# A change to a kernel

A Trainium2 kernel in raw Bass for eight cores. Each change is traced through the code before it is run; then its result is given, and at the end why.

## The inputs

From the reference program:

~~~python
kernel_name = 'mk_seq_preln_d1_jaxref_1024_4ed132'
~~~

The reference program's inputs, by name, type and shape, before any split over the cores:

~~~text
L0_attn_x: float32 [8, 2048, 1024]
L0_attn_wq: float32 [16, 64, 64]
L0_attn_wk: float32 [16, 64, 64]
L0_attn_wv: float32 [16, 64, 64]
L0_attn_w1: float32 [1024, 1024]
L0_attn_w2: float32 [1024, 1024]
L0_attn_gn_scale: float32 [1024]
L0_attn_gn_bias: float32 [1024]
L0_ffn_router_w: float32 [1024, 8]
L0_ffn_w1: float32 [8, 1024, 1024]
L0_ffn_w2: float32 [8, 1024, 1024]
L0_ffn_shared_gate_up: float32 [1024, 2048]
L0_ffn_shared_down: float32 [1024, 1024]
L0_ffn_shared_gate_w: float32 [1024, 1]
~~~

## The kernel

This version passes the check below. Parts that the changes do not touch are left out, as marked.

~~~python
import contextlib
import numpy as np
import ml_dtypes
import concourse.bass as bass
import concourse.mybir as mybir
from concourse.bass_utils import run_bass_kernel_spmd
F32 = mybir.dt.float32
BF16 = mybir.dt.bfloat16
I32 = mybir.dt.int32
AF = mybir.ActivationFunctionType
ALU = mybir.AluOpType
AXX = mybir.AxisListType.X
D = 1024
T = 2048
NH = 16
NE = 8
NT = 16
NG = 8
GT = 256
NX = 10
EPS = 1e-5
CENTER = 1024
EB = 5
CAP = 128 * EB
PAD = CAP
NSB = 256
OVC = 3
ENGINES = ("tensor", "vector", "scalar", "gpsimd", "sync")
class Tok:
    __slots__ = ("sem", "value")
    def __init__(self, sem, value):
        self.sem = sem
        self.value = value
def flat(ws):
    for w in ws:
        if w is None:
            continue
        if isinstance(w, Tok):
            yield w
        else:
            yield from flat(w)
class Prog:
    def __init__(self, nc, stack):
        self.nc = nc
        self.stack = stack
        self.main = {e: [] for e in ENGINES}
        self.rest = {e: [] for e in ENGINES}
        self.queue = self.main
        self.eng_sem = {e: self.sem("m_" + e) for e in ENGINES}
        self.count = {e: 0 for e in ENGINES}
        self.seen = {e: {} for e in ENGINES}
        self.dma_total = {}
    def sem(self, name):
        return self.stack.enter_context(self.nc.semaphore(name))
    def _waits(self, eng, ws):
        best = {}
        for w in flat(ws):
            if w.value > best.get(w.sem.name, (None, 0))[1]:
                best[w.sem.name] = (w.sem, w.value)
        out = []
        seen = self.seen[eng]
        for name, (sem, value) in best.items():
            if seen.get(name, 0) < value:
                seen[name] = value
                out.append((sem, value))
        return out
    def raw(self, eng, fn, *ws):
        need = self._waits(eng, ws)
        def go(e):
            for sem, value in need:
                e.wait_ge(sem, value)
            return fn(e)
        self.queue[eng].append(go)
    def op(self, eng, fn, *ws):
        sem = self.eng_sem[eng]
        self.count[eng] += 1
        self.raw(eng, lambda e: fn(e).then_inc(sem, 1), *ws)
        return Tok(sem, self.count[eng])
    def now(self, *engs):
        return [Tok(self.eng_sem[e], self.count[e]) for e in engs if self.count[e]]
    def dma(self, eng, sem, fn, *ws):
        total = self.dma_total.get(sem.name, 0) + 16
        self.dma_total[sem.name] = total
        self.raw(eng, lambda e: fn(e).then_inc(sem, 16), *ws)
        return Tok(sem, total)
class Banks:
    def __init__(self, banks):
        self.banks = banks
        self.toks = [None] * len(banks)
        self.i = 0
    def take(self):
        k = self.i % len(self.banks)
        self.i += 1
        tok = self.toks[k]
        assert tok != "held"
        self.toks[k] = "held"
        return k, self.banks[k], tok
    def done(self, k, tok):
        self.toks[k] = tok
def merged(*lists):
    keyed = []
    for n, steps in enumerate(lists):
        for i, s in enumerate(steps):
            keyed.append(((i + 0.5) / len(steps), n, i, s))
    keyed.sort(key=lambda x: x[:3])
    for x in keyed:
        x[3]()
def _gammas():
    lin = np.linspace(np.log(1.0 / 512.0), np.log(1.0 / 32.0), NH)
    return 1.0 - np.exp(lin)
def build():
    nc = bass.Bass("TRN2", target_bir_lowering=False)
    st = contextlib.ExitStack()
    def din(name, shape, dt=F32):
        return nc.dram_tensor(name, shape, dt, kind="ExternalInput").ap()
# ... lines 116 to 137 left out
    dout = nc.dram_tensor("out", [T + PAD, D], F32, kind="ExternalOutput").ap()
    dx2r = nc.dram_tensor("x2rd", [T + PAD, D], BF16).ap()
    dwb = nc.dram_tensor("wbd", [NE, 128, 16384], BF16).ap()
    dmeta = nc.dram_tensor("metad", [128 * NSB, 2], I32).ap()
    NPL = EB * NE + 4 * OVC * NE
    base = 16512
    END = 212832
    o = [0]
    def al(name, shape, dt, off=None):
        size = int(np.prod(shape[1:])) * (2 if dt == BF16 else 4)
        if off is None:
            off = o[0]
            o[0] += (size + 31) // 32 * 32
        return nc.alloc_sbuf_tensor_at(name, shape, dt, offset=base + off)
# ... lines 152 to 162 left out
    pos = al("pos", [128, 64], I32)
    meta = al("meta", [128, 2 * EB * NE], I32)
# ... lines 165 to 205 left out
    wdn = al("wdn_sb", [128, 8192], BF16)
    x2T = [al(f"x2T{i}", [128, 8 * GT], BF16) for i in range(2)]
    sgu = al("sgu", [128, 8 * GT], BF16)
# ... lines 209 to 218 left out
    xs = [al(f"xs{i}", [128, 1024], BF16, c1 + 2048 * i) for i in range(5)]
    c1 += 10240
    c3 = Z3 + 65536
    xst = [al("xst0", [128, 8 * CAP], BF16, c1), al("xst1", [128, 8 * CAP], BF16, c3)]
# ... lines 223 to 228 left out
    psum = [st.enter_context(nc.psum_tensor(f"P{k}", [128, 512], F32)) for k in range(8)]
    def as_bf(b):
        return b[:, :].bitcast(BF16)
# ... lines 232 to 241 left out
    s_sct = p.sem("s_sct")
    s_meta = p.sem("s_meta")
# ... lines 244 to 246 left out
    K = {}
    def load_x(t):
        K["x", t] = p.dma("sync", s_xr[t % NX], lambda e: e.dma_start(
            out=xr[t % NX][:, :], in_=dx[128 * t:128 * t + 128, :]), K.get(("out", t - NX)),
            [K[n] for n in ("abd0", "abd1", "vbd0", "vbd1")] if t >= 4 else None)
# ... lines 252 to 261 left out
    def cast_rows(dst, src):
        return lambda e: e.dma_start(out=dst[:, :].rearrange("p (k f) -> p k f", k=8),
                                     in_=src.rearrange("(k p) f -> p k f", p=128))
# ... lines 265 to 279 left out
    metad = dmeta[:, :].rearrange("(p b) c -> p b c", p=128)
    k_pad = p.dma("sync", s_w["pad"], lambda e: e.dma_start(out=metad[:, 0:NPL, :], in_=padv), k_m0)
    ex1v = ext1[:, :].rearrange("p (t c) -> p t c", c=2)
    ex2v = ext2[:, :].rearrange("p (t c) -> p t c", c=2)
    k_id = [p.op("gpsimd", lambda e, v=v: e.iota(
        v[:, :, 0:1].rearrange("p t c -> p (t c)"), pattern=[[128, 16]], base=0,
        channel_multiplier=1)) for v in (ex1v, ex2v)]
# ... lines 287 to 289 left out
        kb, bank, w = rot.take()
        def amm(e, hb_=hb_, bank=bank):
            for s in range(4):
                for o_ in range(2):
                    n = 2 * (4 * hb_ + s) + o_
                    last = e.matmul(bank[:, 128 * s + 64 * o_:128 * s + 64 * o_ + 64],
                                    wq_st[:, 128 * n:128 * n + 128],
                                    wk_st[:, 64 * n:64 * n + 64], start=True, stop=True,
                                    skip_group_check=True)
            return last
# ... lines 300 to 305 left out
    def stats(src, i, k_src):
        sv = stt[:, 12 * i:12 * i + 12]
        v = mv[:, 4 * i:4 * i + 4]
        a = [p.op("vector", lambda e, h=h: e.bn_stats(sv[:, 6 * h:6 * h + 6],
                                                     src[:, 512 * h:512 * h + 512]),
                  k_src, K.get(("mvfree", i))) for h in range(2)]
        k = p.op("vector", lambda e: e.bn_aggr(v[:, 0:2], sv), a)
        k = p.op("vector", lambda e: e.tensor_scalar(v[:, 1:2], v[:, 1:2], EPS, None, ALU.add), k)
        k = p.op("gpsimd", lambda e: e.tensor_tensor(v[:, 2:3], v[:, 1:2], mhalf[:, 0:1], ALU.pow),
                 k, k_mh)
        return k, v
    def shift(v, k):
        return p.op("vector", lambda e: e.scalar_tensor_tensor(
            v[:, 3:4], v[:, 0:1], -1.0, v[:, 2:3], ALU.mult, ALU.mult), k)
    def center():
        k = p.op("vector", lambda e: e.reduce_sum(
            wsm[:, 0:8], wv_st[:, :].rearrange("p (c f) -> p c f", c=8), axis=AXX), k_wst[3])
        k = p.op("vector", lambda e: e.tensor_scalar(
            wsm[:, 0:8], wsm[:, 0:8], 1.0 / 64, None, ALU.mult), k)
        for h in range(2):
            r = slice(64 * h, 64 * h + 64)
            k_vbd.append(p.op("vector", lambda e, h=h, r=r: e.tensor_tensor(
                v_bd[r, :].rearrange("p (c f) -> p c f", c=8)[:, :, 64 * h:64 * h + 64],
                wv_st[r, :].rearrange("p (c f) -> p c f", c=8)[:, :, 64 * h:64 * h + 64],
                wsm[r, 0:8].unsqueeze(2).broadcast_to([64, 8, 64]), ALU.subtract), k, k_z))
            K[f"vbd{h}"] = k_vbd[-1]
    def t0_steps(g):
        steps = []
        par = g % 2
        for i in range(2):
            t = 2 * g + i
            def s_a(t=t, i=i):
                if t + 2 < NT and ("x", t + 2) not in K:
                    load_x(t + 2)
                K["st1", t] = stats(xr[t % NX], t % 2, K["x", t])
            def s_b(t=t, i=i):
                k, v = K["st1", t]
                k = shift(v, k)
                K["ln1", t] = p.op("scalar", lambda e: e.activation(
                    xn[t % 4][:, :], xr[t % NX][:, :], AF.Identity, bias=v[:, 3:4], scale=v[:, 2:3]),
                    k, K.get(("U", t - 4)))
                K["mvfree", t % 2] = K["ln1", t]
            def s_c(t=t, i=i):
                kb, bank, w = rot.take()
                bv = as_bf(bank)
                def tr(e):
                    for k in range(8):
                        last = e.transpose(bv[:, 128 * k:128 * k + 128],
                                           xn[t % 4][:, 128 * k:128 * k + 128], eye[:, :])
                    return last
                k = p.op("tensor", tr, K["ln1", t], w, k_wst[0])
                K["xnt", t] = p.op("scalar", lambda e: e.copy(
                    xnt[par][:, :].rearrange("p (k s) -> p k s", k=8)[:, :, 128 * i:128 * i + 128],
                    bv.rearrange("p (k s) -> p k s", k=8)), k, K.get(("xntfree", g - 2)))
                rot.done(kb, K["xnt", t])
            steps += [s_a, s_b, s_c]
        return steps
    def t1_steps(g):
        par = g % 2
        steps = []
        xv = xnt[par]
        def kx():
            return [K["xnt", 2 * g + i] for i in range(2)]
        def q(m):
            kb, bank, w = rot.take()
            def f(e):
                for j in range(2):
                    c = 2 * m + j
                    last = e.matmul(bank[:, GT * j:GT * j + GT], a_bd[:, 128 * c:128 * c + 128],
                                    xv[:, GT * c:GT * c + GT], start=True, stop=True,
                                    skip_group_check=True)
                return last
            k = p.op("tensor", f, kx(), k_abd, w)
            K["q", g, m] = p.op("scalar", lambda e: e.copy(
                qt[:, 2 * GT * m:2 * GT * m + 2 * GT], bank[:, :]), k, K.get(("qfree", g - 1)))
            rot.done(kb, K["q", g, m])
        def gt(m):
            kb, bank, w = rot.take()
            def f(e):
                for j in range(2):
                    mm = 2 * m + j
                    for k in range(8):
                        last = e.matmul(bank[:, GT * j:GT * j + GT],
                                        w1a[:, 1024 * k + 128 * mm:1024 * k + 128 * mm + 128],
                                        xv[:, GT * k:GT * k + GT], start=(k == 0), stop=(k == 7),
                                        skip_group_check=True)
                return last
            K["gmm", g] = k = p.op("tensor", f, kx(), k_w1a, w)
            K["gate", g, m] = p.op("scalar", lambda e: e.activation(
                gate[par][:, 2 * GT * m:2 * GT * m + 2 * GT], bank[:, :], AF.Silu), k,
                K.get(("omfree", g - 2)))
            rot.done(kb, K["gate", g, m])
        def v(t, i, h):
            kb, bank, w = rot.take()
            def f(e):
                for s in range(4):
                    c = 4 * h + s
                    last = e.matmul(bank[:, 128 * s:128 * s + 128],
                                    xv[:, GT * c + 128 * i:GT * c + 128 * i + 128],
                                    v_bd[:, 128 * c:128 * c + 128], start=True, stop=True,
                                    skip_group_check=True)
                return last
            k = p.op("tensor", f, K["xnt", t], k_vbd, w)
            K["v", t, h] = p.op("vector", lambda e: e.tensor_tensor(
                vt[t % 2][:, 512 * h:512 * h + 512].rearrange("p (n f) -> p n f", f=64),
                bank[:, :].rearrange("p (n f) -> p n f", f=64),
                vtab[:, 16 * t + 8 * h:16 * t + 8 * h + 8].unsqueeze(2).broadcast_to([128, 8, 64]),
                ALU.mult), k, k_con, K.get(("I", t - 2)), K.get(("U", t - 2)))
            rot.done(kb, K["v", t, h])
        def sc(t, i, h):
            ka, bA, wa = rot.take()
            kb, bB, wb = rot.take()
            def f(e):
                for s in range(4):
                    c = 4 * h + s
                    sl = slice(GT * c + 128 * i, GT * c + 128 * i + 128)
                    e.matmul(bA[:, 128 * s:128 * s + 128], xv[0:64, sl], qt[0:64, sl],
                             start=True, stop=True, skip_group_check=True)
                    last = e.matmul(bB[:, 128 * s:128 * s + 128], xv[64:128, sl], qt[64:128, sl],
                                    start=True, stop=True, skip_group_check=True)
                return last
            k = p.op("tensor", f, K["xnt", t], [K["q", g, 2 * h + s] for s in range(2)], wa, wb)
            K["S", t] = k
            dst = pb[(2 * t + h) % 4]
            triv = tri[:, :].unsqueeze(1).broadcast_to([128, 4, 128])
            kk = []
            for n, (kn, b) in enumerate(((ka, bA), (kb, bB))):
                kk.append(p.op("vector", lambda e, n=n, b=b: e.tensor_tensor(
                    dst[:, 512 * n:512 * n + 512].rearrange("p (s f) -> p s f", s=4),
                    b[:, :].rearrange("p (s f) -> p s f", s=4), triv, ALU.mult),
                    k, k_con, K.get(("Ih", 2 * t + h - 4))))
                rot.done(kn, kk[-1])
            K["P", t, h] = kk
        def intra(t, i, h):
            kb, b, w = rot.take()
            src = pb[(2 * t + h) % 4]
            def f(e):
                if t > 0:
                    for s in range(4):
                        c = 4 * h + s
                        e.matmul(b[:, 128 * s:128 * s + 128], sbd[t % 2][:, 128 * c:128 * c + 128],
                                 qt[:, GT * c + 128 * i:GT * c + 128 * i + 128],
                                 start=(s == 0), stop=False, skip_group_check=True)
                for s in range(4):
                    c = 4 * h + s
                    e.matmul(b[0:64, 128 * s:128 * s + 128], vt[t % 2][:, 128 * c:128 * c + 64],
                             src[:, 128 * s:128 * s + 128], start=(t == 0 and s == 0),
                             stop=(s == 3), skip_group_check=True)
                    last = e.matmul(b[64:128, 128 * s:128 * s + 128],
                                    vt[t % 2][:, 128 * c + 64:128 * c + 128],
                                    src[:, 512 + 128 * s:512 + 128 * s + 128],
                                    start=(t == 0 and s == 0), stop=(s == 3), skip_group_check=True)
                return last
            k = p.op("tensor", f, K["P", t, h], K["v", t, h], w, K.get(("sbd", t)),
                     [K["q", g, 2 * h + s] for s in range(2)])
            K["Ih", 2 * t + h] = k
# ... lines 462 to 469 left out
        def upd(t, i):
            if t == NT - 1:
                K["U", t] = None
                return
            def f(e):
                for c in range(8):
                    e.matmul(psum[0][0:64, 64 * c:64 * c + 64], xn[t % 4][:, 128 * c:128 * c + 64],
                             vt[t % 2][:, 128 * c:128 * c + 64], start=(t == 0 and c == 0),
                             stop=True, skip_group_check=True)
                    last = e.matmul(psum[0][64:128, 64 * c:64 * c + 64],
                                    xn[t % 4][:, 128 * c + 64:128 * c + 128],
                                    vt[t % 2][:, 128 * c + 64:128 * c + 128],
                                    start=(t == 0 and c == 0), stop=True, skip_group_check=True)
                return last
            k = p.op("tensor", f, K["v", t, 0], K["v", t, 1], K.get(("sbd", t)), K["ln1", t])
            K["U", t] = k
            dst = sbd[(t + 1) % 2]
# ... lines 487 to 490 left out
        def gnst(t, i):
            kb, bank, w = rot.take()
            def f(e):
                for c in range(8):
                    last = e.matmul(bank[:, 2 * c:2 * c + 2], sq[t % 2][:, 128 * c:128 * c + 128],
                                    sel[:, :], start=True, stop=True, skip_group_check=True)
                return last
            k = p.op("tensor", f, [K["sq", t, h] for h in range(2)], k_con, w)
            K["gst", t] = k
            K["qfree", g] = K["xntfree", g] = k
# ... lines 501 to 504 left out
            K["rs", t] = p.op("gpsimd", lambda e: e.tensor_tensor(
                rstd[:, 32 * par + 16 * i:32 * par + 16 * i + 16], gtmp[:, 16 * i:16 * i + 16],
                mhalf[:, 0:16], ALU.pow), k, k_mh, K.get(("turn", g - 2)))
            K["rstd", g, i] = K["rs", t]
        for m in range(4):
            steps.append(lambda m=m: q(m))
        for i in range(2):
            t = 2 * g + i
            steps.append(lambda t=t, i=i: v(t, i, 0))
            steps.append(lambda t=t, i=i: sc(t, i, 0))
            steps.append(lambda t=t, i=i: v(t, i, 1))
            steps.append(lambda t=t, i=i: sc(t, i, 1))
            steps.append(lambda i=i: gt(2 * i))
            steps.append(lambda t=t, i=i: intra(t, i, 0))
            steps.append(lambda t=t, i=i: upd(t, i))
            steps.append(lambda t=t, i=i: intra(t, i, 1))
            steps.append(lambda i=i: gt(2 * i + 1))
            steps.append(lambda t=t, i=i: gnst(t, i))
        return steps
    def t2_steps(g):
        par = g % 2
        steps = []
        def turn():
            kb, bank, w = rot.take()
            bv = as_bf(bank)
            def f(e):
                for i in range(2):
                    q = 32 * par + 16 * i
                    last = e.transpose(bv[0:16, 128 * i:128 * i + 128], rstd[:, q:q + 16], eye[:, :])
                return last
            k = p.op("tensor", f, [K["rstd", g, i] for i in range(2)], w)
            K["turn", g] = k
            K["rstdt", g] = p.op("scalar", lambda e: e.copy(rstdt[:, :], bv[0:16, 0:GT]), k,
                                 K.get(("bc", g - 1)))
            rot.done(kb, K["rstdt", g])
        def bc(m):
            kb, bank, w = rot.take()
            def f(e):
                for j in range(2):
                    c = 2 * m + j
                    last = e.matmul(bank[:, GT * j:GT * j + GT], selb[:, 128 * c:128 * c + 128],
                                    rstdt[:, :], start=True, stop=True, skip_group_check=True)
                return last
            kp = p.op("tensor", f, K["rstdt", g], k_con, w)
            K["bc", g] = kp
            for j in range(2):
                c = 2 * m + j
                k = p.op("vector", lambda e, c=c, j=j: e.scalar_tensor_tensor(
                    ub[:, :], ret[par][:, GT * c:GT * c + GT], gns[:, c:c + 1],
                    bank[:, GT * j:GT * j + GT], ALU.mult, ALU.mult), kp,
                    [K["ret", 2 * g + i, c // 4] for i in range(2)], K.get("u"))
                K["u"] = K["om", g, c] = p.op("vector", lambda e, c=c: e.scalar_tensor_tensor(
# ... lines 557 to 560 left out
        def om(t, i, h):
            kb, bank, w = rot.take()
            def f(e):
                for k in range(8):
                    last = e.matmul(bank[:, :], gate[par][:, GT * k + 128 * i:GT * k + 128 * i + 128],
                                    w2a[:, 1024 * k + 512 * h:1024 * k + 512 * h + 512],
                                    start=(k == 0), stop=(k == 7))
                return last
            k = p.op("tensor", f, [K["om", g, c] for c in range(8)], K["w2a"], w)
            K["omfree", g] = k
            x = xr[t % NX]
# ... lines 572 to 575 left out
        def ln2a(t):
            K["st2", t] = stats(xr[t % NX], 2 + t % 2, [K["x1", t, 0], K["x1", t, 1]])
        def ln2b(t):
            k, v = K["st2", t]
            k = shift(v, k)
            K["ln2", t] = p.op("scalar", lambda e: e.activation(
                x2t_[t % 2][:, :], xr[t % NX][:, :], AF.Identity, bias=v[:, 3:4], scale=v[:, 2:3]),
                k, K.get(("x2o", t - 2)), K.get(("x2tr", t - 2)))
            K["mvfree", 2 + t % 2] = K["ln2", t]
            K["x2o", t] = p.dma("sync", s_x2o[t % 2], lambda e: e.dma_start(
                out=dx2r[128 * t:128 * t + 128, :], in_=x2t_[t % 2][:, :]), K["ln2", t])
        def tr2(t, i):
            kb, bank, w = rot.take()
            bv = as_bf(bank)
            def tr(e):
                for k in range(8):
                    last = e.transpose(bv[:, 128 * k:128 * k + 128],
                                       x2t_[t % 2][:, 128 * k:128 * k + 128], eye[:, :])
                return last
            k = p.op("tensor", tr, K["ln2", t], w)
            K["x2tr", t] = k
            K["x2T", t] = p.op("scalar", lambda e: e.copy(
# ... lines 598 to 600 left out
        def rt(t, i):
            kb, bank, w = rot.take()
            def f(e):
                for k in range(8):
                    last = e.matmul(bank[:, 0:9], x2T[par][:, GT * k + 128 * i:GT * k + 128 * i + 128],
                                    rout[:, 9 * k:9 * k + 9], start=(k == 0), stop=(k == 7))
                return last
            k = p.op("tensor", f, K["x2T", t], k_rout, w)
            K["lg", t] = p.op("vector", lambda e: e.tensor_copy(
                lg[:, 9 * t:9 * t + 9], bank[:, 0:9]), k)
            rot.done(kb, K["lg", t])
        steps += [lambda: None, turn]
        for m in range(4):
            steps.append(lambda m=m: bc(m))
        t = 2 * g
        steps += [lambda: om(t, 0, 0), lambda: om(t, 0, 1), lambda: ln2a(t),
                  lambda: om(t + 1, 1, 0), lambda: ln2b(t), lambda: om(t + 1, 1, 1),
                  lambda: ln2a(t + 1), lambda: tr2(t, 0), lambda: ln2b(t + 1),
                  lambda: rt(t, 0), lambda: tr2(t + 1, 1), lambda: rt(t + 1, 1)]
        return steps
    lg3 = lg[:, :].rearrange("p (t c) -> p t c", c=9)
    def r_steps(g):
        S = []
        def vec(fn, *ws):
            K["r"] = p.op("vector", fn, K.get("r"), *ws)
            return K["r"]
        def b2(x):
            return x[:, 0:2].unsqueeze(2).broadcast_to([128, 2, 8])
        def v3(x):
            return x[:, :].rearrange("p (t c) -> p t c", c=8)
        tk = [K["lg", 2 * g + i] for i in range(2)]
        l2_ = lg3[:, 2 * g:2 * g + 2, 0:8]
        d_, ex, o1, o2, tm, rk = R16
        mx, c1_, m2, c2_, sm, tp = R2
        rank8, basT, gapT = (rcon[:, 16 * i:16 * i + 16] for i in range(3))
        w1v = ex1v.bitcast(F32)[:, 2 * g:2 * g + 2, 1:2].rearrange("p t c -> p (t c)")
        w2v = ex2v.bitcast(F32)[:, 2 * g:2 * g + 2, 1:2].rearrange("p t c -> p (t c)")
        def first():
            vec(lambda e: e.tensor_reduce(mx[:, :], l2_, AXX, ALU.max), tk, k_con)
            vec(lambda e: e.tensor_tensor(v3(d_), l2_, b2(mx), ALU.subtract))
            K["th"] = p.op("scalar", lambda e: e.activation(ex[:, :], d_[:, :], AF.Tanh, scale=0.5), K["r"])
            K["th2"] = p.op("scalar", lambda e: e.activation(
                th2[:, :], lg3[:, 2 * g:2 * g + 2, 8:9].rearrange("p t c -> p (t c)"), AF.Tanh, scale=0.5),
                tk, K.get("sigd"))
        def choose():
            vec(lambda e: e.scalar_tensor_tensor(o1[:, :], d_[:, :], 0.0, rank8, ALU.is_ge, ALU.mult))
            vec(lambda e: e.tensor_reduce(c1_[:, :], v3(o1), AXX, ALU.max))
            vec(lambda e: e.tensor_tensor(v3(o1), v3(o1), b2(c1_), ALU.is_equal))
            vec(lambda e: e.scalar_tensor_tensor(tm[:, :], o1[:, :], -1e30, d_[:, :], ALU.mult, ALU.add))
            vec(lambda e: e.tensor_reduce(m2[:, :], v3(tm), AXX, ALU.max))
        def choose2():
            vec(lambda e: e.tensor_tensor(v3(o2), v3(tm), b2(m2), ALU.is_equal))
            vec(lambda e: e.tensor_tensor(o2[:, :], o2[:, :], rank8, ALU.mult))
            vec(lambda e: e.tensor_reduce(c2_[:, :], v3(o2), AXX, ALU.max))
            vec(lambda e: e.tensor_tensor(v3(o2), v3(o2), b2(c2_), ALU.is_equal))
            K["selm"] = vec(lambda e: e.tensor_tensor(selm[:, :], o1[:, :], o2[:, :], ALU.add),
                            K.get("cnt"))
        def count():
            kb, bank, w = rot.take()
            def f(e):
                e.matmul(bank[:, 0:16], stri[:, :], selm[:, :], start=True, stop=True,
                         skip_group_check=True)
                return e.matmul(bank[:, 16:32], ones[:, :], selm[:, :], start=True, stop=True,
                                skip_group_check=True)
            K["cnt"] = k = p.op("tensor", f, K["selm"], w, k_con)
            vec(lambda e: e.tensor_copy(pre_[:, :], bank[:, 0:32]), k)
            rot.done(kb, K["r"])
        def weights():
            vec(lambda e: e.tensor_scalar(tm[:, :], ex[:, :], -1.0, 1.0, ALU.mult, ALU.add), K["th"])
            vec(lambda e: e.reciprocal(tm[:, :], tm[:, :]))
            vec(lambda e: e.scalar_tensor_tensor(ex[:, :], ex[:, :], 1.0, tm[:, :], ALU.add, ALU.mult))
            vec(lambda e: e.tensor_reduce(sm[:, :], v3(ex), AXX, ALU.add))
            vec(lambda e: e.reciprocal(sm[:, :], sm[:, :]))
            K["sig", g] = K["sigd"] = p.op("vector", lambda e: e.tensor_scalar(
                sig[:, 2 * g:2 * g + 2], th2[:, :], 0.5, 0.5, ALU.mult, ALU.add), K["th2"])
        def weights2():
            vec(lambda e: e.tensor_copy(w1v, sm[:, :]), k_id)
            vec(lambda e: e.tensor_tensor(tm[:, :], ex[:, :], o2[:, :], ALU.mult))
            vec(lambda e: e.tensor_reduce(tp[:, :], v3(tm), AXX, ALU.add))
            vec(lambda e: e.tensor_tensor(w2v, tp[:, :], sm[:, :], ALU.mult), k_id)
        def ranks():
            vec(lambda e: e.tensor_tensor(rk[:, 0:8], pre_[:, 0:8], carry[:, :], ALU.add), k_cy)
            vec(lambda e: e.tensor_tensor(carry[:, :], carry[:, :], pre_[:, 16:24], ALU.add))
            vec(lambda e: e.tensor_tensor(rk[:, 8:16], pre_[:, 8:16], carry[:, :], ALU.add))
            vec(lambda e: e.tensor_tensor(carry[:, :], carry[:, :], pre_[:, 24:32], ALU.add))
            vec(lambda e: e.scalar_tensor_tensor(tm[:, :], rk[:, :], float(CAP), gapT, ALU.is_ge, ALU.mult))
        def places():
            vec(lambda e: e.tensor_tensor(rk[:, :], rk[:, :], basT, ALU.add))
            vec(lambda e: e.tensor_tensor(rk[:, :], rk[:, :], tm[:, :], ALU.add))
            vec(lambda e: e.tensor_tensor(tm[:, :], rk[:, :], o1[:, :], ALU.mult))
            vec(lambda e: e.tensor_reduce(pf[:, 0:2], v3(tm), AXX, ALU.add))
            vec(lambda e: e.tensor_tensor(tm[:, :], rk[:, :], o2[:, :], ALU.mult))
            vec(lambda e: e.tensor_reduce(pf[:, 2:4], v3(tm), AXX, ALU.add))
        def rows():
            pg = pos[:, 4 * g:4 * g + 4]
            vec(lambda e: e.tensor_copy(ni[:, :], pf[:, :]))
            vec(lambda e: e.tensor_scalar(pg, ni[:, :], 127, 8, ALU.bitwise_and, ALU.logical_shift_left))
            vec(lambda e: e.tensor_scalar(ni[:, :], ni[:, :], 7, None, ALU.logical_shift_right))
            K["pos", g] = vec(lambda e: e.tensor_tensor(pg, pg, ni[:, :], ALU.bitwise_or))
        def scatter(c, i):
            t = 2 * g + i
            ext = (ext1, ext2)[c]
            n = 4 * g + 2 * c + i
            K["sct"] = p.dma("gpsimd", s_sct, lambda e: e.indirect_dma_start(
                out=dmeta[:, :], out_offset=bass.IndirectOffsetOnAxis(ap=pos[:, n:n + 1], axis=0),
                in_=ext[:, 2 * t:2 * t + 2], in_offset=None), K["pos", g], k_id, k_pad)
        S += [first, choose, choose2, weights, weights2, count, ranks, places, rows]
        S += [lambda c=c, i=i: scatter(c, i) for c in range(2) for i in range(2)]
        return S
    def b_steps(g):
        b = g % 2
        steps = []
        def gu(m):
            k1, bG, w1 = rot.take()
            k2, bU, w2 = rot.take()
            def f(bank, col):
                def go(e):
                    for j in range(2):
                        a = col + 128 * (2 * m + j)
                        for k in range(8):
                            last = e.matmul(bank[:, GT * j:GT * j + GT],
                                            wgu[:, 2048 * k + a:2048 * k + a + 128],
                                            x2T[b][:, GT * k:GT * k + GT], start=(k == 0), stop=(k == 7),
                                            skip_group_check=True)
                    return last
                return go
            kg = p.op("tensor", f(bG, 0), K["wgu"], [K["x2T", 2 * g + i] for i in range(2)], w1)
            ks = p.op("scalar", lambda e: e.activation(sgs[:, :], bG[:, :], AF.Silu), kg, K.get("sg"))
            rot.done(k1, ks)
            ku = p.op("tensor", f(bU, 1024), w2)
            K["gu", g] = ku
            k = p.op("vector", lambda e: e.tensor_tensor(
                sgu[:, 2 * GT * m:2 * GT * m + 2 * GT], bU[:, :], sgs[:, :], ALU.mult), ku, ks,
                K.get(("dn", g - 1)))
            rot.done(k2, k)
            K["sg"] = k
            K["sgu", g, m] = k
        def dn(t, i, h):
            kb, bank, w = rot.take()
            def f(e):
                for k in range(8):
                    last = e.matmul(bank[:, :], sgu[:, GT * k + 128 * i:GT * k + 128 * i + 128],
                                    wdn[:, 1024 * k + 512 * h:1024 * k + 512 * h + 512],
                                    start=(k == 0), stop=(k == 7))
                return last
            k = p.op("tensor", f, [K["sgu", g, x] for x in range(4)], K["wdn"], w)
            K["dn", g] = k
            x = xr[t % NX]
            K["b", t, h] = p.op("vector", lambda e: e.scalar_tensor_tensor(
                x[:, 512 * h:512 * h + 512], bank[:, :], sig[:, t:t + 1],
                x[:, 512 * h:512 * h + 512], ALU.mult, ALU.add), k, K["sig", g], K["ln2", t])
            rot.done(kb, K["b", t, h])
            if h == 1:
                K["out", t] = p.dma("sync", s_out[t % NX], lambda e: e.dma_start(
                    out=dout[128 * t:128 * t + 128, :], in_=x[:, :]), K["b", t, 0], K["b", t, 1])
        for m in range(4):
            steps.append(lambda m=m: gu(m))
        for i in range(2):
            for h in range(2):
                steps.append(lambda i=i, h=h: dn(2 * g + i, i, h))
        return steps
    k_cast = {}
    def cast_step(e_, w_, q):
        src = (dwe1, dwe2)[w_]
        def f():
            a = 8192 * w_ + 2048 * q
            k_cast[e_] = p.dma("gpsimd", s_cast[e_], lambda e: e.dma_start(
                out=dwb[e_, :, a:a + 2048].rearrange("p (k f) -> p k f", k=2),
                in_=src[e_, 256 * q:256 * q + 256, :].rearrange("(k p) f -> p k f", p=128)))
        return f
    casts = [cast_step(e_, w_, q) for e_ in range(1, NE) for w_ in range(2) for q in range(4)]
    t00 = t0_steps(0)
    t00.insert(1, center)
    for f in t00:
        f()
    for s in range(NG):
        lists = [t1_steps(s)]
        if s == 0:
            K["w2a"] = p.dma("gpsimd", s_w["w2a"], cast_rows(w2a, dw2a[:, :]))
            K["wgu"] = p.dma("gpsimd", s_w["wgu"], cast_rows(wgu, dwgu[:, :]))
            K["wdn"] = p.dma("gpsimd", s_w["wdn"], cast_rows(wdn, dwdn[:, :]), k_abd, k_vbd)
        if s >= 1:
            lists.append(t2_steps(s - 1))
        if s >= 2:
            lists.append(b_steps(s - 2))
            lists.append(r_steps(s - 2))
        if s >= 1:
            lists.append(casts[8 * (s - 1):8 * s])
        if s + 1 < NG:
            lists.append(t0_steps(s + 1))
        merged(*lists)
    end_1 = p.now("tensor", "vector", "scalar", "gpsimd")
    k_ew = {}
    def ew_load(e_, q, n, *ws):
        w_, k0, kn = 2 * q // n, 16 * q // n % 8, 16 // n
        src = (dwe1, dwe2)[w_]
        a = 8192 * w_ + 1024 * k0
        k_ew[e_, w_] = p.dma("gpsimd", s_ew[2 * e_ + w_], lambda e: e.dma_start(
            out=ew[e_ % 4][:, a:a + 1024 * kn].rearrange("p (k f) -> p k f", k=kn),
            in_=src[e_, 128 * k0:128 * k0 + 128 * kn, :].rearrange("(k p) f -> p k f", p=128)), *ws)
    def ew_ready(e_, *ws):
        for w_ in range(2):
            k_ew[e_, w_] = p.dma("sync", s_ew[2 * e_ + w_], lambda e, w_=w_: e.dma_start(
                out=ew[e_ % 4][:, 8192 * w_:8192 * w_ + 8192], in_=dwb[e_, :, 8192 * w_:8192 * w_ + 8192]),
                k_cast[e_], *ws)
    for q in range(4):
        ew_load(0, q, 4, end_1)
    merged(t2_steps(NG - 1), b_steps(NG - 2), r_steps(NG - 2))
    end_2 = [p.now("tensor", "vector", "scalar"), K["x2o", NT - 1], K["x2o", NT - 2]]
    ew_ready(1, end_2)
    rl = r_steps(NG - 1)
    bl = b_steps(NG - 1)
    merged(rl[:9], bl[:4])
    merged(rl[9:], bl[4:])
    vecf = K["r"]
    k = p.op("vector", lambda e: e.tensor_reduce(flag[:, :], carry[:, :], AXX, ALU.max), vecf)
    K["nov"] = p.op("vector", lambda e: e.tensor_scalar(
        nov[:, :], flag[:, :], float(CAP + 1), None, ALU.is_ge), k)
    end_b = [p.now("tensor", "vector", "scalar"), [K["out", NT - 1 - i] for i in range(NX)]]
    k_out = end_b[1]
    k_meta = p.dma("sync", s_meta, lambda e: e.dma_start(
        out=meta[:, :].rearrange("p (b c) -> p b c", c=2), in_=metad[:, 0:EB * NE, :]), K["sct"])
    metaf = meta[:, :].bitcast(F32)
    def gather(e_, i):
        b = EB * e_ + i
        K["xs", e_, i] = p.dma("gpsimd", s_xs[i], lambda e: e.indirect_dma_start(
            out=xs[i][:, :], out_offset=None, in_=dx2r[:, :],
            in_offset=bass.IndirectOffsetOnAxis(ap=meta[:, 2 * b:2 * b + 1], axis=0)),
            k_meta, k_pre, end_1, end_2, K.get(("xtr", e_ - 1, i)))
    def flip(e_, i):
        kb, bank, w = rot.take()
        bv = as_bf(bank)
        def f(e):
            for k in range(8):
                last = e.transpose(bv[:, 128 * k:128 * k + 128], xs[i][:, 128 * k:128 * k + 128], eye[:, :])
            return last
        k = p.op("tensor", f, K["xs", e_, i], w)
        K["xtr", e_, i] = k
        K["xst", e_, i] = p.op("vector", lambda e: e.tensor_copy(
            xst[e_ % 2][:, :].rearrange("p (k s) -> p k s", k=8)[:, :, 128 * i:128 * i + 128],
            bv.rearrange("p (k s) -> p k s", k=8)), k, K.get(("L1", e_ - 2)),
            end_1 if e_ % 2 == 0 else end_b)
        rot.done(kb, K["xst", e_, i])
    HC = CAP // 2
    def l1(e_, c, f_):
        kb, bank, w = rot.take()
        def f(e):
            for k in range(8):
                last = e.matmul(bank[:, 0:HC], ew[e_ % 4][:, 1024 * k + 128 * f_:1024 * k + 128 * f_ + 128],
                                xst[e_ % 2][:, CAP * k + HC * c:CAP * k + HC * c + HC],
                                start=(k == 0), stop=(k == 7))
            return last
        k = p.op("tensor", f, [K["xst", e_, i] for i in range(EB)], k_ew[e_, 0], w)
        K["L1", e_] = k
        K["h", e_, c] = p.op("scalar", lambda e: e.activation(
            hT[e_ % 2][:, CAP * f_ + HC * c:CAP * f_ + HC * c + HC], bank[:, 0:HC], AF.Silu), k,
            K.get(("L2", e_ - 2)), end_b)
        rot.done(kb, K["h", e_, c])
    def l2(e_, i):
        n = EB * e_ + i
        ky = []
        for h in range(2):
            kb, bank, w = rot.take()
            def f(e, h=h, bank=bank):
                for k in range(8):
                    last = e.matmul(bank[:, :], hT[e_ % 2][:, CAP * k + 128 * i:CAP * k + 128 * i + 128],
                                    ew[e_ % 4][:, 8192 + 1024 * k + 512 * h:8192 + 1024 * k + 512 * h + 512],
                                    start=(k == 0), stop=(k == 7))
                return last
            k = p.op("tensor", f, K["h", e_, (128 * i + 127) // HC], k_ew[e_, 1], w)
            K["L2", e_] = k
            y = p.op("scalar", lambda e, h=h, bank=bank: e.mul(
                yb[n % 4][:, 512 * h:512 * h + 512], bank[:, :], metaf[:, 2 * n + 1:2 * n + 2]), k,
                K.get(("acc", n - 4)), end_2, end_b)
            rot.done(kb, y)
            ky.append(y)
        K["acc", n] = p.dma("gpsimd", s_acc[n % 4], lambda e: e.indirect_dma_start(
            out=dout[:, :], out_offset=bass.IndirectOffsetOnAxis(ap=meta[:, 2 * n:2 * n + 1], axis=0),
            in_=yb[n % 4][:, :], in_offset=None, compute_op=ALU.add), ky, k_out,
            [K["acc", EB * e_ - 1 - q] for q in range(4)] if e_ else None)
    for i in range(EB):
        gather(0, i)
    for i in range(EB):
        flip(0, i)
        gather(1, i)
    for q in (2, 3):
        ew_ready(q, end_b)
    for e_ in range(NE):
        if 1 <= e_ and e_ + 3 < NE:
            ew_ready(e_ + 3, K["L2", e_ - 1])
        for c in range(2):
            for f_ in range(8):
                l1(e_, c, f_)
                m = 8 * c + f_
                if e_ + 1 < NE and m % 3 == 2:
                    flip(e_ + 1, m // 3)
        for i in range(EB):
            l2(e_, i)
            if e_ + 2 < NE:
                gather(e_ + 2, i)
    k_acc = [K["acc", EB * NE - 1 - q] for q in range(4)]
    p.raw("gpsimd", lambda e: e.nop(), k_acc, k_out)
    for eng in ("tensor", "vector", "scalar"):
        p.raw(eng, lambda e: e.nop(), K["nov"])
    p.raw("sync", lambda e: e.nop(), K["nov"], end_b, [K[n, e_] for n in ("L1", "L2") for e_ in (NE - 2, NE - 1)])
    p.queue = p.rest
    k_om = p.dma("sync", s_meta, lambda e: e.dma_start(
        out=ovm[:, :].rearrange("p (b c) -> p b c", c=2), in_=metad[:, EB * NE:NPL, :]), k_acc)
    ovf = ovm[:, :].bitcast(F32)
    last = None
    for e_ in range(NE):
        for w_, src in enumerate((dwe1, dwe2)):
            kw = p.dma("gpsimd", s_ovw, lambda e, e_=e_, w_=w_, src=src: e.dma_start(
                out=ew[0][:, 8192 * w_:8192 * w_ + 8192].rearrange("p (k f) -> p k f", k=8),
                in_=src[e_, :, :].rearrange("(k p) f -> p k f", p=128)), last, K["L2", NE - 1])
        for c in range(OVC):
            n0 = 4 * (OVC * e_ + c)
            kf = []
            for i in range(4):
                n = n0 + i
                kx = p.dma("gpsimd", s_xs[i], lambda e, n=n, i=i: e.indirect_dma_start(
                    out=xs[i][:, :], out_offset=None, in_=dx2r[:, :],
                    in_offset=bass.IndirectOffsetOnAxis(ap=ovm[:, 2 * n:2 * n + 1], axis=0)), last, k_om)
                kb, bank, w = rot.take()
                bv = as_bf(bank)
                def fl(e, i=i, bv=bv):
                    for q in range(8):
                        m = e.transpose(bv[:, 128 * q:128 * q + 128], xs[i][:, 128 * q:128 * q + 128],
                                        eye[:, :])
                    return m
                k = p.op("tensor", fl, kx, w)
                kf.append(p.op("vector", lambda e, i=i, bv=bv: e.tensor_copy(
                    xst[0][:, 0:4096].rearrange("p (k s) -> p k s", k=8)[:, :, 128 * i:128 * i + 128],
                    bv.rearrange("p (k s) -> p k s", k=8)), k, K.get("ovl1")))
                rot.done(kb, kf[-1])
            kh = []
            for f_ in range(8):
                kb, bank, w = rot.take()
                def f1(e, f_=f_, bank=bank):
                    for q in range(8):
                        m = e.matmul(bank[:, :], ew[0][:, 1024 * q + 128 * f_:1024 * q + 128 * f_ + 128],
                                     xst[0][:, 512 * q:512 * q + 512], start=(q == 0), stop=(q == 7))
                    return m
                K["ovl1"] = k = p.op("tensor", f1, kf, kw, w)
                kh.append(p.op("scalar", lambda e, f_=f_, bank=bank: e.activation(
                    hT[0][:, 512 * f_:512 * f_ + 512], bank[:, :], AF.Silu), k, K.get("ovl2")))
                rot.done(kb, kh[-1])
            done = []
            for i in range(4):
                n = n0 + i
                ky = []
                for h in range(2):
                    kb, bank, w = rot.take()
                    def f2(e, i=i, h=h, bank=bank):
                        for q in range(8):
                            m = e.matmul(bank[:, :], hT[0][:, 512 * q + 128 * i:512 * q + 128 * i + 128],
                                         ew[0][:, 8192 + 1024 * q + 512 * h:8192 + 1024 * q + 512 * h + 512],
                                         start=(q == 0), stop=(q == 7))
                        return m
                    K["ovl2"] = k = p.op("tensor", f2, kh, w)
                    ky.append(p.op("scalar", lambda e, i=i, h=h, n=n, bank=bank: e.mul(
                        yb[i][:, 512 * h:512 * h + 512], bank[:, :], ovf[:, 2 * n + 1:2 * n + 2]), k,
                        k_acc, last, k_om))
                    rot.done(kb, ky[-1])
                done.append(p.dma("gpsimd", s_acc[i], lambda e, i=i, n=n: e.indirect_dma_start(
                    out=dout[:, :], out_offset=bass.IndirectOffsetOnAxis(ap=ovm[:, 2 * n:2 * n + 1], axis=0),
                    in_=yb[i][:, :], in_offset=None, compute_op=ALU.add), ky, done))
            last = [done, K["ovl1"], K["ovl2"]]
    p.raw("gpsimd", lambda e: e.nop(), last)
    with nc.Block() as block:
        def body(eng):
            def go(e):
                for f in p.main[eng]:
                    f(e)
                if p.rest[eng]:
                    with e.If(e.value_load(nov[0:1, 0:1]) > 0):
                        for f in p.rest[eng]:
                            f(e)
            return go
        block.tensor(body("tensor"))
        block.vector(body("vector"))
        block.scalar(body("scalar"))
        block.gpsimd(body("gpsimd"))
        block.sync(body("sync"))
    st.close()
    return nc
def _host_prep(inputs):
# ... lines 988 to 1010 left out
    for t in range(NT):
        vtab[:, t, :] = np.exp(-(128 * t + p - CENTER)[:, None] * lgam[None, :])
    etab = EPS * vtab ** 2
    tri = (p[None, :] >= p[:, None]).astype(np.float32)
    stri = (p[None, :] > p[:, None]).astype(np.float32)
    rcon = np.zeros((128, 48), np.float32)
    e8 = np.arange(8)
    rcon[:, 0:16] = np.tile(8.0 - e8, 2)[None, :]
    rcon[:, 16:32] = np.tile(CAP * e8, 2)[None, :]
    rcon[:, 32:48] = np.tile(CAP * (NE - 1) + (512 * OVC - CAP) * e8, 2)[None, :]
    rout = np.concatenate([np.asarray(inputs["L0_ffn_router_w"]),
                           np.asarray(inputs["L0_ffn_shared_gate_w"])], axis=1)
    return {
# ... lines 1024 to 1029 left out
        "we1": f32(inputs["L0_ffn_w1"]), "we2": f32(inputs["L0_ffn_w2"]),
        "wgu": f32(inputs["L0_ffn_shared_gate_up"]), "wdn": f32(inputs["L0_ffn_shared_down"]),
        "eye": bf(np.eye(128)), "tri": bf(tri), "stri": bf(stri), "ones": bf(np.ones((128, 128))),
        "sel": bf(sel), "selb": bf(selb.reshape(16, -1)),
# ... lines 1034 to 1050 left out
~~~

## The check

Each version is built for the chip and then run in the instruction-level simulator with its race detector on. The run must end, and the outputs must be finite and agree with the reference within bounds. A version can fail by a data race, a semaphore race, a deadlock, NaN or inf, wrong values, a read of memory that it has not written, or a refusal by the build. The simulator fills memory that was never written with NaN and refuses most reads of bytes that still belong to an earlier tile.

## Change 1, to the kernel above

~~~diff
--- before.py
+++ after.py
@@ -677,7 +677,7 @@
             vec(lambda e: e.tensor_copy(w1v, sm[:, :]), k_id)
             vec(lambda e: e.tensor_tensor(tm[:, :], ex[:, :], o2[:, :], ALU.mult))
             vec(lambda e: e.tensor_reduce(tp[:, :], v3(tm), AXX, ALU.add))
-            vec(lambda e: e.tensor_tensor(w2v, tp[:, :], sm[:, :], ALU.mult), k_id)
+            K["w12", g] = vec(lambda e: e.tensor_tensor(w2v, tp[:, :], sm[:, :], ALU.mult), k_id)
         def ranks():
             vec(lambda e: e.tensor_tensor(rk[:, 0:8], pre_[:, 0:8], carry[:, :], ALU.add), k_cy)
             vec(lambda e: e.tensor_tensor(carry[:, :], carry[:, :], pre_[:, 16:24], ALU.add))
@@ -703,11 +703,12 @@
             n = 4 * g + 2 * c + i
             K["sct"] = p.dma("gpsimd", s_sct, lambda e: e.indirect_dma_start(
                 out=dmeta[:, :], out_offset=bass.IndirectOffsetOnAxis(ap=pos[:, n:n + 1], axis=0),
-                in_=ext[:, 2 * t:2 * t + 2], in_offset=None), K["pos", g], k_id, k_pad)
+                in_=ext[:, 2 * t:2 * t + 2], in_offset=None), K["pos", g],
+                K["w12", g], k_id, k_pad)
         S += [first, choose, choose2, weights, weights2, count, ranks, places, rows]
         S += [lambda c=c, i=i: scatter(c, i) for c in range(2) for i in range(2)]
         return S
-    def b_steps(g):
+    def b_steps(g, apart=False):
         b = g % 2
         steps = []
         def gu(m):
@@ -735,7 +736,8 @@
             rot.done(k2, k)
             K["sg"] = k
             K["sgu", g, m] = k
-        def dn(t, i, h):
+        held = {}
+        def dn_mm(i, h):
             kb, bank, w = rot.take()
             def f(e):
                 for k in range(8):
@@ -743,8 +745,11 @@
                                     wdn[:, 1024 * k + 512 * h:1024 * k + 512 * h + 512],
                                     start=(k == 0), stop=(k == 7))
                 return last
-            k = p.op("tensor", f, [K["sgu", g, x] for x in range(4)], K["wdn"], w)
-            K["dn", g] = k
+            K["dn", g] = p.op("tensor", f, [K["sgu", g, x] for x in range(4)], K["wdn"], w)
+            held[i, h] = kb, bank, K["dn", g]
+        def dn_add(i, h):
+            kb, bank, k = held[i, h]
+            t = 2 * g + i
             x = xr[t % NX]
             K["b", t, h] = p.op("vector", lambda e: e.scalar_tensor_tensor(
                 x[:, 512 * h:512 * h + 512], bank[:, :], sig[:, t:t + 1],
@@ -755,9 +760,13 @@
                     out=dout[128 * t:128 * t + 128, :], in_=x[:, :]), K["b", t, 0], K["b", t, 1])
         for m in range(4):
             steps.append(lambda m=m: gu(m))
+        if apart:
+            for fn in (dn_mm, dn_add):
+                steps += [lambda i=i, h=h, fn=fn: fn(i, h) for i in range(2) for h in range(2)]
+            return steps
         for i in range(2):
             for h in range(2):
-                steps.append(lambda i=i, h=h: dn(2 * g + i, i, h))
+                steps.append(lambda i=i, h=h: (dn_mm(i, h), dn_add(i, h)))
         return steps
     k_cast = {}
     def cast_step(e_, w_, q):
@@ -805,21 +814,34 @@
                 k_cast[e_], *ws)
     for q in range(4):
         ew_load(0, q, 4, end_1)
-    merged(t2_steps(NG - 1), b_steps(NG - 2), r_steps(NG - 2))
+    (_, turn, bc0, bc1, bc2, bc3, om00, om01, ln2a0, om10, ln2b0, om11, ln2a1, tr20, ln2b1, rt0,
+     tr21, rt1) = t2_steps(NG - 1)
+    gu60, gu61, gu62, gu63, *dn6 = b_steps(NG - 2, True)
+    gu70, gu71, gu72, gu73, *dn7 = b_steps(NG - 1)
+    first6, choose6, choose26, weights6, weights26, count6, ranks6, places6, rows6, *sct6 = r_steps(NG - 2)
+    for f in (first6, choose6, gu60, choose26, turn, bc0, bc1, bc2, bc3, gu61, gu62, om00, om01,
+              weights6, count6, om10, ln2a0, om11, ln2b0, ln2a1, gu63, tr20, ln2b1, ranks6, rt0, tr21,
+              places6, dn6[0], rows6, weights26, dn6[4], rt1):
+        f()
+    for f in sct6:
+        f()
     end_2 = [p.now("tensor", "vector", "scalar"), K["x2o", NT - 1], K["x2o", NT - 2]]
-    ew_ready(1, end_2)
-    rl = r_steps(NG - 1)
-    bl = b_steps(NG - 1)
-    merged(rl[:9], bl[:4])
-    merged(rl[9:], bl[4:])
+    first7, choose7, choose27, weights7, weights27, count7, ranks7, places7, rows7, *sct7 = r_steps(NG - 1)
+    for f in (first7, choose7, choose27, dn6[1], dn6[2], weights7, count7, ranks7, places7, rows7,
+              weights27):
+        f()
+    for f in sct7:
+        f()
+    k_meta = p.dma("sync", s_meta, lambda e: e.dma_start(
+        out=meta[:, :].rearrange("p (b c) -> p b c", c=2), in_=metad[:, 0:EB * NE, :]), K["sct"])
     vecf = K["r"]
+    for f in (dn6[3], *dn6[5:], gu70, gu71, gu72, gu73, *dn7):
+        f()
     k = p.op("vector", lambda e: e.tensor_reduce(flag[:, :], carry[:, :], AXX, ALU.max), vecf)
     K["nov"] = p.op("vector", lambda e: e.tensor_scalar(
         nov[:, :], flag[:, :], float(CAP + 1), None, ALU.is_ge), k)
     end_b = [p.now("tensor", "vector", "scalar"), [K["out", NT - 1 - i] for i in range(NX)]]
     k_out = end_b[1]
-    k_meta = p.dma("sync", s_meta, lambda e: e.dma_start(
-        out=meta[:, :].rearrange("p (b c) -> p b c", c=2), in_=metad[:, 0:EB * NE, :]), K["sct"])
     metaf = meta[:, :].bitcast(F32)
     def gather(e_, i):
         b = EB * e_ + i
@@ -850,7 +872,8 @@
                                 xst[e_ % 2][:, CAP * k + HC * c:CAP * k + HC * c + HC],
                                 start=(k == 0), stop=(k == 7))
             return last
-        k = p.op("tensor", f, [K["xst", e_, i] for i in range(EB)], k_ew[e_, 0], w)
+        k = p.op("tensor", f, [K["xst", e_, i] for i in range(HC * c // 128, (HC * c + HC - 1) // 128 + 1)],
+                 k_ew[e_, 0], w)
         K["L1", e_] = k
         K["h", e_, c] = p.op("scalar", lambda e: e.activation(
             hT[e_ % 2][:, CAP * f_ + HC * c:CAP * f_ + HC * c + HC], bank[:, 0:HC], AF.Silu), k,
@@ -880,11 +903,11 @@
             [K["acc", EB * e_ - 1 - q] for q in range(4)] if e_ else None)
     for i in range(EB):
         gather(0, i)
-    for i in range(EB):
+    ew_ready(1, end_2, K["xs", 0, EB - 1])
+    for i in range((EB + 1) // 2):
         flip(0, i)
         gather(1, i)
-    for q in (2, 3):
-        ew_ready(q, end_b)
+    ew_ready(2, end_b, K["xs", 1, (EB + 1) // 2 - 1])
     for e_ in range(NE):
         if 1 <= e_ and e_ + 3 < NE:
             ew_ready(e_ + 3, K["L2", e_ - 1])
@@ -892,12 +915,19 @@
             for f_ in range(8):
                 l1(e_, c, f_)
                 m = 8 * c + f_
-                if e_ + 1 < NE and m % 3 == 2:
-                    flip(e_ + 1, m // 3)
+                if e_ == 0 and m in (1, 3):
+                    i = EB // 2 + (m + 1) // 2
+                    flip(0, i)
+                    gather(1, i)
+                    if i == EB - 1:
+                        ew_ready(3, K["xs", 1, i])
+                n = (m - 6) // 2 if e_ == 0 else m // 3
+                if e_ + 1 < NE and (m >= 6 and m % 2 == 1 if e_ == 0 else m % 3 == 2):
+                    flip(e_ + 1, n)
+                    if e_ + 2 < NE:
+                        gather(e_ + 2, n)
         for i in range(EB):
             l2(e_, i)
-            if e_ + 2 < NE:
-                gather(e_ + 2, i)
     k_acc = [K["acc", EB * NE - 1 - q] for q in range(4)]
     p.raw("gpsimd", lambda e: e.nop(), k_acc, k_out)
     for eng in ("tensor", "vector", "scalar"):
~~~

### Trace

1. The hunks, in order.
- `weights2` stores its last token as `K["w12", g]`, and `scatter` waits on it (vector semaphore, ext1/ext2).
- `b_steps(g, apart)` splits `dn` into `dn_mm` (takes a rot bank) and `dn_add` (returns it through `held`).
- The tail after `ew_load(0)` becomes hand-ordered lists. `end_2` is taken before dn6[1..3] and the remaining adds, and `k_meta` moves ahead of dn6[3] and those adds.
- `l1` waits only on the xst blocks of its half.
- `ew_ready(1)`, `ew_ready(2)` and `ew_ready(3)` move and gain waits on `K["xs", ...]`. `ew_ready(3)` drops its explicit `end_b`.
- Flips 3 and 4 of expert 0 move inside its l1 loop. Gathers for `e_+2` follow the flips instead of l2.

2. Unpack counts. `t2_steps` gives 2 + 4 + 12 = 18 steps. The names are `_`, turn, bc0..bc3 and twelve more, in the printed order om, om, ln2a, om, ln2b, om, ln2a, tr2, ln2b, rt, tr2, rt. `r_steps` gives 9 + 4. `b_steps(6, True)` gives 4 gu + 8, so dn6[0..3] are matmuls and dn6[4..7] are adds. `b_steps(7)` gives 4 + 4. The comprehension binds `i`, `h` and `fn` as defaults, so no late binding occurs.

3. Do the keys exist when used? `r_steps(NG - 1)` reads `K["lg", 14]` and `K["lg", 15]` at the call, and rt0 and rt1 ran in the first list. dn6[4] needs `K["sig", 6]`, and weights6 precedes it. gu70 needs `K["x2T", 14..15]`, set by tr20 and tr21. dn6[0] needs sgu of all four m, and gu63 is earlier. Every key is present.

4. Router scratch under the new order. ranks6 writes `tm`, and places6 reads it with only rt0 and tr21 between, neither touching `tm`. weights26 now runs after rows6, reading `ex`, `o2` and `sm`. Does anything overwrite them first? first7, choose27 and weights7 all come later, and each `vec` waits on `K.get("r")`. The scalar Tanh of first7 writes `ex` after waiting on a `K["r"]` beyond weights26. `d_` is rewritten by first7 after weights6 waited on `K["th"]`, inside the same chain. `selm` waits on `K.get("cnt")`. `th2` waits on `K.get("sigd")`.

5. Scatter source. In the tail `K["pos", g]` no longer covers w1v and w2v, because weights26 follows rows6. `K["w12", g]` is the last vec of weights2 and its value is larger than pos. `_waits` keeps the maximum, so the gpsimd queue waits for both. In the steady loop weights2 is step 4 and scatters are steps 9..12, so the key is set. This closes the row-weight race that the move would otherwise open.

6. Held banks. dn6[0] takes one bank and dn6[4] returns it. dn6[1] and dn6[2] then hold two, count7 takes and returns the next, and dn6[3] takes another. dn6[5], dn6[6] and dn6[7] return three before gu70 takes any. The definition of `rot` is left out, but `psum` has 8 banks with psum[0] used by upd; at most four consecutive takes happen before the returns, so `assert tok != "held"` needs a ring of only four. Each add waits for its own matmul token, and the next taker waits for the add. The Trainium skill's PSUM page asks for synchronisation by bank, and that is what these tokens give.

7. sgu reuse. gu70 overwrites sgu after `K.get(("dn", g - 1))`. At that call `K["dn", 6]` is the token of dn6[3], the last of four matmuls on tensor, whose matmuls complete in order per the TensorE page. x2T[0] is read only by gu60..gu63, all before `end_2`.

8. Does a smaller `end_2` uncover something? It now misses dn6[1..3] and the adds for rows 12 and 13 except dn6[4]. Before, b7 also ran after `end_2`, using the same wdn, sgu and sig. xr slots 2 and 3 were still read by out DMAs that `end_2` never named, so a region freed by `end_2` alone could not safely hold them. All t2 steps of group 7 and all r6 vector work stay ahead of it. `K["x2o", 14]` and `K["x2o", 15]` exist by then.

9. k_meta moved earlier. It waits on `K["sct"]`, whose value is the full total of 64 scatters × 16 = 1024, so no partial count can satisfy it. That fits the DMA page's warning about shared semaphores. `meta` has its own allocation. Previously `k_meta` sat behind the final out DMAs on sync, which delayed the gathers past b7. Now gathers into xs may overlap gu70 and dn7. Their explicit waits are `k_meta, k_pre, end_1, end_2`. Is xs overlaid on something b7 uses? The lines defining `c1` and the overlay are left out. The visible lines put xs at `c1` and xst0 directly after it, the latter guarded by `end_1`. Nothing printed shows a b7 buffer there, so this remains the residual risk.

10. l1 waits. HC = 320. c = 0 gives range(0, 3), blocks 0..2, columns 0..383 covering 0..319. c = 1 gives range(2, 5), covering 256..639 for 320..639. While l1(0, 0, 2) reads columns 0..319 of each k, flip(0, 3) writes 384..511 and flip(0, 4) writes 512..639, which are disjoint bytes.

11. Expert loop, first trip. m = 1 gives i = 2 + 1 = 3, m = 3 gives i = 4, both before c = 1 begins at m = 8. Flips of expert 1 fall at m = 7, 9, 11, 13, 15 with n = 0..4, each followed by gather(2, n). Middle trip e_ = 3: m = 2, 5, 8, 11, 14 give n = 0..4, flip(4, n) then gather(5, n). The gather waits on `K["xtr", 4, n]`, set just before, so xs[n] is free. flip(4, n) waits on the final `K["L1", 2]` before rewriting xst[0]. Trip 6 flips expert 7 and gathers nothing; trip 7 does neither.

12. Weight loads. `ew_ready(1, end_2, K["xs", 0, 4])` keeps its old guards. `ew_ready(2, end_b, K["xs", 1, 2])` names an existing gather, since the loop covers i = 0..2. Does `ew_ready(3, K["xs", 1, 4])` lose `end_b`? It sits on the sync queue behind ew_ready(2), whose `wait_ge` calls for `end_b` already held that sequencer, and `seen` would have dropped a repeat anyway. `k_cast[3]` is inside ew_ready.

13. Semaphore and hang check. Sync waits s_xs[4] ≥ 16 for gather(0, 4). gather(1, 4) adds only after flip(0, 4), which waited for the full 16, so its increments cannot fill the first count. The same holds for 32 with gather(2, 2) after flip(1, 2). Every token is created before its use in one global emission order shared by all queues, so a wait cycle cannot form. In particular the sync wait on `K["sct"]` needs only scatters whose vector and tensor producers were emitted earlier.

14. Final reduction. `vecf` is the last vec of weights27, beyond the final carry update in ranks7. nov follows, and `end_b` still counts all tensor, vector and scalar work plus outs 6..15.

15. Weighing. No fault is found in the printed lines. The riskiest ordering change is weights26 after rows6, closed by `K["w12", g], k_id, k_pad`. The riskiest new overlap is gather into xs beside b7, which rests on `end_1, end_2` and an overlay not printed. The forecast is a pass, with a data race as the main alternative.

Verdict before the run: it passes the check (chance of passing: 84 in 100).

### Result

The version passed the check. It also gave the right result on a Trainium2 chip.

## Why change 1 passed

A near version failed with a data race:

~~~text
RaceCondition: Single-core race (core 0)
READ(ext1_52) without proper synchronization with prior op WRITE(ext1_52) which is DVE instruction #773, but this READ is only synchronized with DVE instructions through #772. The current op is SDMA packets on SWDGE queue 0 (qPoolDynamic) engines 0,1,2,3,4,5,6,7,8,9,10,11,12,13,14,15 (#89 on engine 0).
Prior Instruction I-12214 : DVE TensorCopy out=[dt.float32@ext1_52_set+25:[[32, 128], [2, 2]]] in=[dt.float32@r2_4_69_set:[[2, 128], [1, 2]]]  update:S[m_vector]++1
[cut]
~~~

From that version to this one:

~~~diff
--- before.py
+++ after.py
@@ -678,5 +678,5 @@
             vec(lambda e: e.tensor_tensor(tm[:, :], ex[:, :], o2[:, :], ALU.mult))
             vec(lambda e: e.tensor_reduce(tp[:, :], v3(tm), AXX, ALU.add))
-            vec(lambda e: e.tensor_tensor(w2v, tp[:, :], sm[:, :], ALU.mult), k_id)
+            K["w12", g] = vec(lambda e: e.tensor_tensor(w2v, tp[:, :], sm[:, :], ALU.mult), k_id)
         def ranks():
             vec(lambda e: e.tensor_tensor(rk[:, 0:8], pre_[:, 0:8], carry[:, :], ALU.add), k_cy)
@@ -704,5 +704,6 @@
             K["sct"] = p.dma("gpsimd", s_sct, lambda e: e.indirect_dma_start(
                 out=dmeta[:, :], out_offset=bass.IndirectOffsetOnAxis(ap=pos[:, n:n + 1], axis=0),
-                in_=ext[:, 2 * t:2 * t + 2], in_offset=None), K["pos", g], k_id, k_pad)
+                in_=ext[:, 2 * t:2 * t + 2], in_offset=None), K["pos", g],
+                K["w12", g], k_id, k_pad)
         S += [first, choose, choose2, weights, weights2, count, ranks, places, rows]
         S += [lambda c=c, i=i: scatter(c, i) for c in range(2) for i in range(2)]
~~~

The easiest break is in the tail order: `weights26` now runs after `rows6`, and `weights27` after `rows7`. The token `K["pos", g]` therefore precedes the vector writes of `w1v` and `w2v`, which the scatter DMA reads through `in_=ext[:, 2 * t:2 * t + 2]`. The line that keeps this right is `K["w12", g], k_id, k_pad`. `K["w12", g]` is the last of the four `vec` calls in `weights2`, so waiting for it covers both writes.

The near version lacks only this token. Its message names a `DVE TensorCopy` into `ext1_52_set+25` with two elements of step 2. For g = 6, `w1v` starts at element 2 * 12 + 1 = 25, so the write is `vec(lambda e: e.tensor_copy(w1v, sm[:, :]), k_id)` in `weights26`. It is DVE #773, while the SWDGE read was ordered only through #772, which is likely the last `vec` of `rows6`, the one behind `K["pos", g]`. The token covers three vector instructions beyond #773.

In the kernel before the change, `weights2` preceded `rows` in `S`, and every `vec` waits on `K.get("r")`, so `K["pos", g]` covered these writes. The deciding rule is in the code and the message: a DMA is ordered behind vector work only as far as the waits its queue has passed prove it.

The trace in hindsight. The forecast was right. Step 5 decided it, and the near version's message bears it out.

Step 9 is false in "full total of 64 scatters × 16 = 1024": 8 groups of 4 scatters make 32, and 32 × 16 = 512. The token is still the full total, so its conclusion stands.

Step 7 is false in "x2T[0] is read only by gu60..gu63": `rt` reads `x2T[par]` too, and `gu` of every even group reads it. Nothing rewrites it in the tail, so the step still closes.

Step 9 left the xs overlay open, and step 6 the size of `rot`, both on left-out lines; step 8 inferred the ew overlay. The pass settles these for the simulated schedule. The chip result was right too.

To carry over. When a producer step is moved after the step whose token its reader waits on, check that the reader (here an indirect DMA reading `ext`) also waits on the moved step's last write. Work out the element offset to see which write it is.
